# A change to a kernel

A Trainium2 kernel in raw Bass for eight cores. Each change is traced through the code before it is run; then its result is given, and at the end why.

## The inputs

From the reference program:

~~~python
kernel_name = 'mk_sandwich_d1_jaxref_2048_acc702'
def setup_inputs(seed: int = 0):
    np.random.seed(seed)
    _w = jnp.asarray
    def _L0_attn_setup():
        import jax, jax.numpy as jnp
        import numpy as np
        B, L, C, K = (4, 1024, 32, 64)
        key = jax.random.key(seed)
        k1, k2, k3, k4, k5 = jax.random.split(key, 5)
        scale = 1.0 / np.sqrt(K)
        return {'x': jax.random.normal(k1, (B, L, C * K), dtype=jnp.float32), 'Wqkv': jax.random.normal(k2, (C, K, 3 * K), dtype=jnp.float32) * scale, 'bqkv': jax.random.normal(k3, (C, 3 * K), dtype=jnp.float32) * 0.02, 'Wout': jax.random.normal(k4, (K, K), dtype=jnp.float32) * scale, 'bout': jax.random.normal(k5, (K,), dtype=jnp.float32) * 0.02}
    _L0_attn_in = _L0_attn_setup()
    def _L0_ffn_setup():
        import jax, jax.numpy as jnp
        import numpy as np
        DIM_IN = 2048
        DIM_HIDDEN = 8192
        key = jax.random.key(seed)
        k_x, k_g, k_u, k_d = jax.random.split(key, 4)
        s_in = 1.0 / np.sqrt(DIM_IN)
        s_hid = 1.0 / np.sqrt(DIM_HIDDEN)
        x = jax.random.normal(k_x, (4, 2048, DIM_IN), dtype=jnp.float32)
        w_gate = jax.random.uniform(k_g, (DIM_HIDDEN, DIM_IN), jnp.float32, -s_in, s_in)
        w_up = jax.random.uniform(k_u, (DIM_HIDDEN, DIM_IN), jnp.float32, -s_in, s_in)
        w_down = jax.random.uniform(k_d, (DIM_IN, DIM_HIDDEN), jnp.float32, -s_hid, s_hid)
        return {'x': x, 'w_gate': w_gate, 'w_up': w_up, 'w_down': w_down}
    _L0_ffn_in = _L0_ffn_setup()
    _d = {
        "L0_attn_x": _L0_attn_in["x"],
        "L0_attn_Wqkv": _L0_attn_in["Wqkv"],
        "L0_attn_bqkv": _L0_attn_in["bqkv"],
        "L0_attn_Wout": _L0_attn_in["Wout"],
        "L0_attn_bout": _L0_attn_in["bout"],
        "L0_ffn_w_gate": _L0_ffn_in["w_gate"],
        "L0_ffn_w_up": _L0_ffn_in["w_up"],
        "L0_ffn_w_down": _L0_ffn_in["w_down"],
    }
    _x0 = _d["L0_attn_x"]
    _d["L0_attn_x"] = jax.random.normal(jax.random.fold_in(jax.random.key(seed), 1), (4, 4096, 2048), dtype=_x0.dtype)
    del _x0
    return _d
~~~

## The kernel

This version passes the check below.

~~~python
import numpy as np
import concourse.bass as bass
import concourse.mybir as mybir
from concourse.bass_utils import run_bass_kernel_spmd
F32 = mybir.dt.float32
BF16 = mybir.dt.bfloat16
AF = mybir.ActivationFunctionType
ALU = mybir.AluOpType
NCORES = 8
D = 2048
HID = 8192
TOK = 2048
TS = 64
NS = TOK // TS
STEPS = 8
NG = NS * STEPS
W = 512
SPW = W // TS
NW = TOK // W
NHT = HID // 128
NFT = D // 128
NDT = D // 128
EPS = 1e-5
INV = 1.0 / D
G0 = 70
GRP = 192
GU = 2 * NHT
WSLOTS = GRP // 3
FIRST = -2 * STEPS
END = G0 + NW * WSLOTS + 7
RING = 5
CAST_SEMS = 8
LNK = {3: 2, 2: 4, 1: 6}
G1 = G0 - 1
G2 = (G1 + 3) // 4 * 4
def window_slot(g):
    if g < G0 or g >= G0 + NW * WSLOTS:
        return None, None
    return (g - G0) // WSLOTS, (g - G0) % WSLOTS
def groups_of(g):
    w, m = window_slot(g)
    return [] if w is None else [(p, w, 3 * m + p) for p in range(3)]
def weighed_in(g):
    return g + 2 if g < G1 else g + 1
def context_in(g):
    return g + 3 if g < G1 else g + 2
def steps_in(slot_of, g):
    return [n for n in (g - 3, g - 2, g - 1) if 0 <= n < NG and slot_of(n) == g]
def es_buffer(g):
    return g % 4 if g < G2 else (g - G2) % 3
def es_users():
    prev = {}
    held = {}
    for g in range(NG):
        prev[g] = held.get(es_buffer(g))
        held[es_buffer(g)] = g
    return prev
def ln_subchunk(ln, s):
    c = s + 2 if ln == 1 else s - 1
    return c if 0 <= c < NS else None
def stat_uses():
    n = {}
    for g in range(FIRST, END):
        s, k = divmod(g, STEPS)
        for ln in (3, 2, 1):
            c = ln_subchunk(ln, s)
            if k == LNK[ln] and c is not None:
                n[ln, c] = len(n)
    return n
def pool_order():
    out = []
    nxt = 4
    for n in range(GRP):
        while nxt < NS and n >= (26 + 9.5 * (nxt - 4) if nxt <= 10 else 83 + 15 * (nxt - 10)):
            out.append(("x", nxt))
            nxt += 1
        out.append(("w", n))
    return out + [("x", s) for s in range(nxt, NS)]
def build_program():
    nc = bass.Bass("TRN2", target_bir_lowering=False)
    xH = nc.dram_tensor("xH", [NS * 128, NFT * TS], F32, kind="ExternalInput").ap()
    wgT = nc.dram_tensor("wgH", [HID, D], F32, kind="ExternalInput").ap()
    wuT = nc.dram_tensor("wuH", [HID, D], F32, kind="ExternalInput").ap()
    wdT = nc.dram_tensor("wdH", [HID, D], F32, kind="ExternalInput").ap()
    wqkv_d = nc.dram_tensor("wqkv", [128, 48 * 128], F32, kind="ExternalInput").ap()
    wout_d = nc.dram_tensor("wout4", [128, 128], F32, kind="ExternalInput").ap()
    bias_d = nc.dram_tensor("bias8", [8, 1024], F32, kind="ExternalInput").ap()
    ind_d = nc.dram_tensor("ind", [24, W], F32, kind="ExternalInput").ap()
    ident_d = nc.dram_tensor("ident", [128, 128], F32, kind="ExternalInput").ap()
    bo_d = nc.dram_tensor("bo", [128, 1], F32, kind="ExternalInput").ap()
    wc = nc.dram_tensor("wc", [GRP * 128, D], BF16, kind="Internal").ap()
    x2w = nc.dram_tensor("x2w", [NS * 128, NFT * TS], BF16, kind="Internal").ap()
    yT = nc.dram_tensor("yT", [D, TOK], F32, kind="ExternalOutput").ap()
    x2v = x2w.rearrange("(s p) c -> p s c", p=128)
    yTv = yT.rearrange("(f p) tok -> p f tok", p=128)
    A_ = nc.alloc_sbuf_tensor
    wqkv_sb = A_("wqkv_sb", [128, 48 * 128], BF16)
    wout_sb = A_("wout_sb", [128, 128], BF16)
    ones_sb = A_("ones_sb", [128, 128], BF16)
    ident_sb = A_("ident_sb", [128, 128], BF16)
    ind_sb = A_("ind_sb", [24, W], BF16)
    brow_sb = A_("brow_sb", [24, 1024], BF16)
    bo_sb = A_("bo_sb", [128, 1], F32)
    cst_sb = A_("cst_sb", [128, 2], F32)
    nc.const_aps.register(F32, EPS, cst_sb.ap()[:, 0:1])
    nc.const_aps.register(F32, 1.0, cst_sb.ap()[:, 1:2])
    w_sb = [A_(f"w_sb{i}", [128, 16 * 128], BF16) for i in range(RING)]
    xs_sb = A_("xs_sb", [128, 6 * NFT * TS], BF16)
    xn1_sb = [A_(f"xn1_sb{i}", [128, NFT * TS], BF16) for i in range(2)]
    kd_sb = [A_(f"kd_sb{i}", [128, 32 * TS], BF16) for i in range(2)]
    q_sb = [A_(f"q_sb{i}", [128, 16 * TS], BF16) for i in range(2)]
    v_sb = [A_(f"v_sb{i}", [128, 16 * TS], BF16) for i in range(2)]
    es_sb = [A_(f"es_sb{i}", [128, 2 * 32 * TS], BF16) for i in range(3)]
    zs_sb = A_("zs_sb", [128, 2 * 16 * TS], BF16)
    zf_sb = [A_(f"zf_sb{i}", [128, 2 * TS], BF16) for i in range(2)]
    rz_sb = [A_(f"rz_sb{i}", [128, 2 * TS], BF16) for i in range(2)]
    u_sb = A_("u_sb", [128, 2 * TS], BF16)
    msq_sb = A_("msq_sb", [128, TS], F32)
    var_sb = A_("var_sb", [128, TS], F32)
    a_sb = A_("a_sb", [128, TS], BF16)
    b_sb = A_("b_sb", [128, TS], BF16)
    xn2_sb = [A_(f"xn2_sb{i}", [128, NFT * W], BF16) for i in range(2)]
    gated_sb = A_("gated_sb", [128, NHT * W], BF16)
    e1_sb = A_("e1_sb", [128, W], F32)
    m_sb = [A_(f"m_sb{i}", [128, W], BF16) for i in range(2)]
    sq4_sb = A_("sq4_sb", [128, W], BF16)
    mean4_sb = A_("mean4_sb", [128, W], F32)
    var4_sb = A_("var4_sb", [128, W], F32)
    a4_sb = A_("a4_sb", [128, W], BF16)
    b4_sb = A_("b4_sb", [128, W], BF16)
    P_ = nc.alloc_psum_tensor
    fps = [P_(f"fps{i}", [128, W], F32) for i in range(4)]
    cps = [P_(f"cps{i}", [128, W], F32) for i in range(2)]
    qps = P_("qps", [128, W], F32)
    sps = P_("sps", [128, W], F32)
    xs = xs_sb.ap().rearrange("p (r f t) -> p r f t", r=6, f=NFT)
    gated = gated_sb.ap()
    x2r = gated[:, 16 * W:32 * W]
    x2rv = x2r.rearrange("p (s f t) -> p f s t", s=SPW, f=NFT)
    stage = gated[:, 32 * W:64 * W].bitcast(F32)
    es_bufs = [b.ap() for b in es_sb] + [gated[:, 56 * W:64 * W]]
    def es4(g):
        return es_bufs[es_buffer(g)].rearrange("p (j e t) -> p j e t", j=2, e=32)
    def jt(t):
        return t.rearrange("p (j t) -> p j t", t=TS)
    def over_f(row, n=NFT):
        return row.unsqueeze(1).broadcast_to([128, n, row.shape[-1]])
    sem = {n: nc.alloc_semaphore(n) for n in (
        "wqkv_in", "wout_in", "ind_in", "ident_in", "bias_in", "bo_in", "brow_in", "x2r_in",
        "ffn_mm", "z_mm", "ctx_mm", "qkv_mm", "stat_mm", "y2stat_mm",
        "act_chain", "exp_done", "rz_done", "sig_done", "y2_done", "sq4_done", "qkv_out",
        "ao_done", "sq_done", "msq_done", "rstd_done", "mean4_done", "ex4_done", "rstd4_done",
        "const_done", "brow_done", "dve_chain", "s_done", "z_done", "u_done", "p_done", "pre_done",
        "t1_done", "gated_done", "var_done", "stat_free", "x2_done", "xn2_done", "xn1_done",
        "var4_done", "fin_done")}
    for i in range(4):
        for n in ("x_in", "x2_out", "y_out"):
            sem[f"{n}{i}"] = nc.alloc_semaphore(f"{n}{i}")
    for i in range(RING):
        sem[f"w_in{i}"] = nc.alloc_semaphore(f"w_in{i}")
    for i in range(CAST_SEMS):
        sem[f"cast{i}"] = nc.alloc_semaphore(f"cast{i}")
    use = stat_uses()
    prev_user = es_users()
    def w_source(i):
        if i < GU:
            src = wgT if i % 2 == 0 else wuT
            return src[(i // 2) * 128:(i // 2 + 1) * 128, :]
        dt, qr = divmod(i - GU, 4)
        r0 = (qr * 16 + dt) * 128
        return wdT[r0:r0 + 128, :]
    with nc.Block() as block:
        @block.gpsimd
        def _(p):
            def load_x(s):
                if s >= 4:
                    p.wait_ge(sem[f"x2_out{s % 4}"], 16 * (s // 4))
                    p.wait_ge(sem["xn2_done"], s - 3)
                p.dma_start(out=xs[:, s % 4, :, :], in_=xH[s * 128:(s + 1) * 128, :]
                            ).then_inc(sem[f"x_in{s % 4}"], 16)
            load_x(0)
            p.dma_start(out=wqkv_sb.ap(), in_=wqkv_d).then_inc(sem["wqkv_in"], 16)
            p.dma_start(out=wout_sb.ap(), in_=wout_d).then_inc(sem["wout_in"], 16)
            p.dma_start(out=ident_sb.ap(), in_=ident_d).then_inc(sem["ident_in"], 16)
            p.dma_start(out=ind_sb.ap(), in_=ind_d).then_inc(sem["ind_in"], 16)
            for s in (1, 2, 3):
                load_x(s)
            for kind, n in pool_order():
                if kind == "x":
                    load_x(n)
                    continue
                b = n % CAST_SEMS
                if n >= CAST_SEMS:
                    p.wait_ge(sem[f"cast{b}"], 16 * (n // CAST_SEMS))
                p.dma_start(out=wc[n * 128:(n + 1) * 128, :], in_=w_source(n)
                            ).then_inc(sem[f"cast{b}"], 16)
            for b in range(CAST_SEMS):
                p.wait_ge(sem[f"cast{b}"], 16 * (GRP // CAST_SEMS))
            for b in range(4):
                p.wait_ge(sem[f"x_in{b}"], 16 * (NS // 4))
        @block.sync
        def _(s):
            def load_w(n):
                b = n % RING
                i = n % GRP
                if n >= RING:
                    s.wait_ge(sem["ffn_mm"], n - RING + 1)
                if n < GRP:
                    s.wait_ge(sem[f"cast{i % CAST_SEMS}"], 16 * (i // CAST_SEMS + 1))
                s.dma_start(out=w_sb[b].ap(), in_=wc[i * 128:(i + 1) * 128, :]
                            ).then_inc(sem[f"w_in{b}"], 16)
            def spill(c):
                s.wait_ge(sem["x2_done"], c + 1)
                s.dma_start(out=x2v[:, c, :], in_=xs[:, c % 4, :, :]
                            ).then_inc(sem[f"x2_out{c % 4}"], 16)
            def residual(w):
                for b in range(4):
                    s.wait_ge(sem[f"x2_out{b}"], 16 * 2 * (w + 1))
                s.wait_ge(sem["ffn_mm"], GRP * (w + 1))
                s.dma_start(out=x2r.rearrange("p (s c) -> p s c", s=SPW),
                            in_=x2v[:, SPW * w:SPW * (w + 1), :]).then_inc(sem["x2r_in"], 16)
            def store(w, b):
                s.wait_ge(sem["fin_done"], 4 * w + b + 1)
                s.dma_start(out=yTv[:, 4 * b:4 * b + 4, w * W:(w + 1) * W],
                            in_=stage[:, b * 4 * W:(b + 1) * 4 * W]
                            .rearrange("p (f t) -> p f t", f=4)).then_inc(sem[f"y_out{b}"], 16)
            s.dma_start(out=gated[0:8, 0:2048].bitcast(F32), in_=bias_d).then_inc(sem["bias_in"], 16)
            s.dma_start(out=bo_sb.ap(), in_=bo_d).then_inc(sem["bo_in"], 16)
            s.wait_ge(sem["brow_done"], 1)
            for part in range(3):
                s.dma_start(out=brow_sb.ap()[8 * part:8 * part + 8, :],
                            in_=gated[0:8, (4 + part) * 1024:(5 + part) * 1024]
                            ).then_inc(sem["brow_in"], 16)
            for g in range(0, END + 6):
                c, k = divmod(g - 13, STEPS)
                if k == 0 and 0 <= c < NS:
                    spill(c)
                w, m = divmod(g - G0, WSLOTS)
                if 1 <= w <= NW and 5 <= m <= 8:
                    store(w - 1, m - 5)
                for _, ww, i in groups_of(g + 2):
                    n = GRP * ww + i
                    load_w(n)
                    if ww >= 1 and i == RING - 1:
                        residual(ww - 1)
                if g == G0 + NW * WSLOTS:
                    residual(NW - 1)
            s.wait_ge(sem["bo_in"], 16)
            s.wait_ge(sem["brow_in"], 48)
            s.wait_ge(sem["x2r_in"], 16 * NW)
            for b in range(RING):
                s.wait_ge(sem[f"w_in{b}"], 16 * len(range(b, GRP * NW, RING)))
            for b in range(4):
                s.wait_ge(sem[f"x2_out{b}"], 16 * (NS // 4))
                s.wait_ge(sem[f"y_out{b}"], 16 * NW)
        @block.tensor
        def _(t):
            def gate_up(w, i):
                n = GRP * w + i
                h = i // 2
                t.wait_ge(sem[f"w_in{n % RING}"], 16 * (n // RING + 1))
                if i == 0:
                    t.wait_ge(sem["xn2_done"], SPW * (w + 1))
                if i >= 4:
                    t.wait_ge(sem["t1_done" if i % 2 == 0 else "gated_done"], w * NHT + h - 1)
                elif w and i < 2:
                    t.wait_ge(sem["y2_done"], NDT * w - 1 + i)
                elif w:
                    t.wait_ge(sem["mean4_done" if i == 2 else "ex4_done"], w)
                elif i >= 2:
                    t.wait_ge(sem["rz_done"], G1)
                for ft in range(NFT):
                    mm = t.matmul(out=fps[(i + 2) % 4].ap(),
                                  lhsT=w_sb[n % RING].ap()[:, ft * 128:(ft + 1) * 128],
                                  rhs=xn2_sb[w % 2].ap()[:, ft * W:(ft + 1) * W],
                                  start=(ft == 0), stop=(ft == NFT - 1))
                mm.then_inc(sem["ffn_mm"], 1)
            def down(w, i):
                n = GRP * w + i
                dt, qr = divmod(i - GU, 4)
                t.wait_ge(sem[f"w_in{n % RING}"], 16 * (n // RING + 1))
                if dt == 0:
                    t.wait_ge(sem["gated_done"], w * NHT + 16 * (qr + 1))
                if qr == 0 and dt == 0:
                    t.wait_ge(sem["t1_done"], w * NHT + NHT - 1)
                elif qr == 0 and dt == 1:
                    t.wait_ge(sem["gated_done"], w * NHT + NHT - 1)
                elif qr == 0:
                    t.wait_ge(sem["y2_done"], w * NDT + dt - 1)
                for sh in range(16):
                    h = 16 * qr + sh
                    mm = t.matmul(out=fps[2 + dt % 2].ap(),
                                  lhsT=w_sb[n % RING].ap()[:, sh * 128:(sh + 1) * 128],
                                  rhs=gated[:, h * W:(h + 1) * W],
                                  start=(h == 0), stop=(h == NHT - 1))
                mm.then_inc(sem["ffn_mm"], 1)
            def y2_stats(w, dt):
                n = w * NDT + dt
                if dt == 0:
                    t.wait_ge(sem["t1_done"], (w + 1) * NHT)
                    t.wait_ge(sem["gated_done"], (w + 1) * NHT)
                t.wait_ge(sem["y2_done"], n + 1)
                t.matmul(out=fps[0].ap(), lhsT=ones_sb.ap(),
                         rhs=xn2_sb[w % 2].ap()[:, dt * W:(dt + 1) * W],
                         start=(dt == 0), stop=(dt == NDT - 1), skip_group_check=True)
                t.wait_ge(sem["sq4_done"], n + 1)
                t.matmul(out=fps[1].ap(), lhsT=ones_sb.ap(), rhs=sq4_sb.ap(),
                         start=(dt == 0), stop=(dt == NDT - 1), skip_group_check=True
                         ).then_inc(sem["y2stat_mm"], 1)
            def ffn(w, i):
                if i < GU:
                    gate_up(w, i)
                else:
                    down(w, i)
                if i == 0 and w:
                    y2_stats(w - 1, NDT - 1)
                if i >= GU + 5 and (i - GU - 5) % 4 == 0:
                    y2_stats(w, (i - GU - 5) // 4)
            def context(g):
                c, k = divmod(g, STEPS)
                if g == 0:
                    t.wait_ge(sem["wout_in"], 16)
                if k == 0 and c:
                    t.wait_ge(sem["ao_done"], c)
                if g < G1:
                    t.wait_ge(sem["p_done"], g + 1)
                else:
                    t.wait_ge(sem["pre_done"], g - G1 + 1)
                halves = (0, 1) if g < G1 else (0,)
                for b in (0, 1):
                    for j in halves:
                        for par in (0, 1):
                            mm = t.matmul(
                                out=jt(cps[b].ap()[64 * par:64 * par + 64, :]),
                                lhsT=wout_sb.ap()[:, 64 * par:64 * par + 64],
                                rhs=es4(g)[:, j, 16 * b + par:16 * b + 16:2, :],
                                start=(k == 0 and j == 0),
                                stop=(k == STEPS - 1 and j == halves[-1]),
                                tile_position=(0, 64 * par), skip_group_check=True)
                mm.then_inc(sem["ctx_mm"], 1)
            def sum_z(g):
                if g == 0:
                    t.wait_ge(sem["ident_in"], 16)
                if g >= 2:
                    t.wait_ge(sem["rz_done"], g - 1)
                t.wait_ge(sem["exp_done"], g + 1)
                for e in range(32):
                    mm = t.matmul(out=jt(fps[g % 2].ap()[:, 0:2 * TS]), lhsT=ident_sb.ap(),
                                  rhs=es4(g)[:, :, e, :], start=(e == 0), stop=(e == 31))
                mm.then_inc(sem["z_mm"], 1)
            def qkv(c, k):
                n = 8 * c + k
                if n == 0:
                    t.wait_ge(sem["wqkv_in"], 16)
                    t.wait_ge(sem["ind_in"], 16)
                    t.wait_ge(sem["brow_in"], 48)
                if k == 0:
                    t.wait_ge(sem["xn1_done"], c + 1)
                if n:
                    t.wait_ge(sem["qkv_out"], n)
                x = jt(xn1_sb[c % 2].ap())
                t.matmul(out=qps.ap(), lhsT=brow_sb.ap()[:, k * 128:(k + 1) * 128], rhs=ind_sb.ap(),
                         start=True, stop=False, skip_group_check=True)
                for i in range(8):
                    out = qps.ap()[:, i * TS:(i + 1) * TS]
                    if k < 4:
                        cp, r0 = 8 * (k // 2) + i, 64 * (k % 2)
                        mm = t.matmul(out=out,
                                      lhsT=wqkv_sb.ap()[r0:r0 + 64, cp * 128:(cp + 1) * 128],
                                      rhs=x[r0:r0 + 64, cp, :], start=False, stop=(i == 7),
                                      tile_position=(r0, 0), skip_group_check=True)
                    else:
                        j = 8 * (k - 4) + i
                        mm = t.matmul(out=out, lhsT=wqkv_sb.ap()[:, (16 + j) * 128:(17 + j) * 128],
                                      rhs=x[:, j % 16, :], start=False, stop=(i == 7),
                                      skip_group_check=True)
                mm.then_inc(sem["qkv_mm"], 1)
            def stats(ln, c):
                n = use[ln, c]
                r = 4 if ln == 3 else c % 4
                if n:
                    t.wait_ge(sem["stat_free"], n)
                t.wait_ge(sem["sq_done"], n + 1)
                for ft in range(NFT):
                    mm = t.matmul(out=sps.ap()[:, 0:2 * TS].rearrange("p (a t) -> p a t", a=2),
                                  lhsT=ones_sb.ap(), rhs=xs[:, r:6:5 - r, ft, :],
                                  start=(ft == 0), stop=(ft == NFT - 1))
                mm.then_inc(sem["stat_mm"], 1)
            t.wait_ge(sem["const_done"], 1)
            for g in range(FIRST, END):
                s, k = divmod(g, STEPS)
                for p, w, i in groups_of(g):
                    if p == 0:
                        ffn(w, i)
                for n in steps_in(context_in, g):
                    context(n)
                if 0 <= g - 1 < G1:
                    sum_z(g - 1)
                if 0 <= s + 1 < NS:
                    qkv(s + 1, k)
                for p, w, i in groups_of(g):
                    if p == 1:
                        ffn(w, i)
                for ln in (3, 2, 1):
                    c = ln_subchunk(ln, s)
                    if k == LNK[ln] and c is not None:
                        stats(ln, c)
                for p, w, i in groups_of(g):
                    if p == 2:
                        ffn(w, i)
                if g == G0 + NW * WSLOTS:
                    y2_stats(NW - 1, NDT - 1)
        @block.scalar
        def _(a):
            chain = [0]
            def act(**kw):
                a.activation(**kw).then_inc(sem["act_chain"], 1)
                chain[0] += 1
                a.wait_ge(sem["act_chain"], chain[0])
            def silu(w, i):
                n = w * NHT + i // 2
                e1 = e1_sb.ap()
                a.wait_ge(sem["ffn_mm"], GRP * w + i + 1)
                if n:
                    a.wait_ge(sem["sig_done"], n)
                act(out=e1, in_=fps[(i + 2) % 4].ap(), func=AF.Exp, scale=-1.0)
                act(out=e1, in_=e1, func=AF.Ln, bias=1.0)
                if n >= 2:
                    a.wait_ge(sem["gated_done"], n - 1)
                a.activation(out=m_sb[n % 2].ap(), in_=e1, func=AF.Exp, scale=-1.0
                             ).then_inc(sem["sig_done"], 1)
            def y2_out(w, dt):
                n = w * NDT + dt
                y = xn2_sb[w % 2].ap()[:, dt * W:(dt + 1) * W]
                a.wait_ge(sem["ffn_mm"], GRP * w + GU + 4 * dt + 4)
                a.activation(out=y, in_=fps[2 + dt % 2].ap(), func=AF.Copy
                             ).then_inc(sem["y2_done"], 1)
                a.wait_ge(sem["y2_done"], n + 1)
                if n:
                    a.wait_ge(sem["y2stat_mm"], n)
                a.activation(out=sq4_sb.ap(), in_=y, func=AF.Square).then_inc(sem["sq4_done"], 1)
            def ffn(w, i):
                if i < GU:
                    if i % 2 == 0:
                        silu(w, i)
                elif (i - GU) % 4 == 3:
                    y2_out(w, (i - GU) // 4)
            def moments4(w):
                a.wait_ge(sem["y2stat_mm"], NDT * (w + 1))
                if w:
                    a.wait_ge(sem["fin_done"], 4 * w)
                a.activation(out=mean4_sb.ap(), in_=fps[0].ap(), func=AF.Copy, scale=INV
                             ).then_inc(sem["mean4_done"], 1)
                a.activation(out=var4_sb.ap(), in_=fps[1].ap(), func=AF.Copy, scale=INV
                             ).then_inc(sem["ex4_done"], 1)
            def rstd4(w):
                a.wait_ge(sem["var4_done"], w + 1)
                act(out=var4_sb.ap(), in_=var4_sb.ap(), func=AF.Ln, bias=EPS)
                a.activation(out=a4_sb.ap(), in_=var4_sb.ap(), func=AF.Exp, scale=-0.5
                             ).then_inc(sem["rstd4_done"], 1)
            def mean_sq(ln, c):
                n = use[ln, c]
                a.wait_ge(sem["stat_mm"], n + 1)
                a.activation(out=msq_sb.ap(), in_=sps.ap()[:, 0:TS], func=AF.Square, scale=INV
                             ).then_inc(sem["msq_done"], 1)
            def rstd(ln, c):
                n = use[ln, c]
                a.wait_ge(sem["var_done"], n + 1)
                act(out=var_sb.ap(), in_=var_sb.ap(), func=AF.Ln, bias=EPS)
                a.activation(out=a_sb.ap(), in_=var_sb.ap(), func=AF.Exp, scale=-0.5
                             ).then_inc(sem["rstd_done"], 1)
            def squares(ln, c):
                n = use[ln, c]
                r = 4 if ln == 3 else c % 4
                if ln == 1:
                    a.wait_ge(sem[f"x_in{r}"], 16 * (c // 4 + 1))
                elif ln == 2:
                    a.wait_ge(sem["x2_done"], c + 1)
                else:
                    a.wait_ge(sem["ao_done"], c + 1)
                if n:
                    a.wait_ge(sem["stat_mm"], n)
                a.activation(out=xs[:, 5, :, :], in_=xs[:, r, :, :], func=AF.Square
                             ).then_inc(sem["sq_done"], 1)
            def attn_out(c):
                a.wait_ge(sem["ctx_mm"], STEPS * (c + 1))
                if c == 0:
                    a.wait_ge(sem["bo_in"], 16)
                else:
                    a.wait_ge(sem["x2_done"], c)
                a.activation(out=xs[:, 4, 0:8, :], in_=jt(cps[0].ap()), func=AF.Identity,
                             bias=bo_sb.ap()[:, 0:1])
                a.activation(out=xs[:, 4, 8:16, :], in_=jt(cps[1].ap()), func=AF.Identity,
                             bias=bo_sb.ap()[:, 0:1]).then_inc(sem["ao_done"], 1)
            def qkv_out(c, k):
                a.wait_ge(sem["qkv_mm"], 8 * c + k + 1)
                if k < 4:
                    dst = jt(kd_sb[c % 2].ap())[:, 16 * (k // 2) + k % 2:16 * (k // 2) + 16:2, :]
                elif k < 6:
                    dst = jt(q_sb[c % 2].ap()[:, (k - 4) * W:(k - 3) * W])
                else:
                    dst = jt(v_sb[c % 2].ap()[:, (k - 6) * W:(k - 5) * W])
                if c >= 2:
                    a.wait_ge(sem["u_done" if k >= 6 else "s_done"], STEPS * (c - 1))
                a.activation(out=dst, in_=jt(qps.ap()), func=AF.Copy).then_inc(sem["qkv_out"], 1)
            def inv_z(g):
                rz = rz_sb[g % 2].ap()
                if g < G1:
                    a.wait_ge(sem["z_mm"], g + 1)
                    z = fps[g % 2].ap()[:, 0:2 * TS]
                else:
                    a.wait_ge(sem["z_done"], g - G1 + 1)
                    z = zf_sb[g % 2].ap()
                if g >= 2:
                    a.wait_ge(sem["u_done"], g - 1)
                act(out=rz, in_=z, func=AF.Ln)
                a.activation(out=rz, in_=rz, func=AF.Exp, scale=-1.0).then_inc(sem["rz_done"], 1)
            def exp(g):
                es = es_bufs[es_buffer(g)]
                a.wait_ge(sem["s_done"], g + 1)
                a.activation(out=es, in_=es, func=AF.Exp, scale=0.125).then_inc(sem["exp_done"], 1)
            a.wait_ge(sem["const_done"], 2)
            for g in range(FIRST, END):
                s, k = divmod(g, STEPS)
                w, m = divmod(g - G0, WSLOTS)
                for p, ww, i in groups_of(g - 1):
                    if p == 2:
                        ffn(ww, i)
                for ln in (2, 1):
                    c = ln_subchunk(ln, s)
                    if k == LNK[ln] and c is not None:
                        squares(ln, c)
                for ln in (3, 2, 1):
                    c = ln_subchunk(ln, s)
                    if k == LNK[ln] + 1 and c is not None:
                        mean_sq(ln, c)
                if G1 <= g - 1 < NG:
                    inv_z(g - 1)
                if 0 <= g < NG:
                    exp(g)
                if 0 <= g - 1 < G1:
                    inv_z(g - 1)
                for ln in (3, 2, 1):
                    c = ln_subchunk(ln, s)
                    if k == LNK[ln] + 1 and c is not None:
                        rstd(ln, c)
                if 1 <= w <= NW and m == 0:
                    moments4(w - 1)
                if 1 <= w <= NW and m == 1:
                    rstd4(w - 1)
                c = ln_subchunk(3, s)
                if k == 1 and c is not None:
                    attn_out(c)
                    squares(3, c)
                for p, ww, i in groups_of(g):
                    if p < 2:
                        ffn(ww, i)
                if 0 <= s + 1 < NS:
                    qkv_out(s + 1, k)
        @block.vector
        def _(v):
            chain = [0]
            def link(op):
                op.then_inc(sem["dve_chain"], 1)
                chain[0] += 1
            def linked():
                v.wait_ge(sem["dve_chain"], chain[0])
            def scores(g):
                c, k = divmod(g, STEPS)
                if k == 0:
                    v.wait_ge(sem["qkv_out"], 8 * c + 6)
                if prev_user[g] is not None:
                    v.wait_ge(sem["ctx_mm"], prev_user[g] + 1)
                q = jt(q_sb[c % 2].ap())[:, 2 * k:2 * k + 2, :]
                kd = jt(kd_sb[c % 2].ap())
                v.tensor_tensor(out=es4(g), in0=q.unsqueeze(2).broadcast_to([128, 2, 32, TS]),
                                in1=kd.unsqueeze(1).broadcast_to([128, 2, 32, TS]), op=ALU.mult
                                ).then_inc(sem["s_done"], 1)
            def sum_z(g):
                es = es4(g)
                zs = zs_sb.ap().rearrange("p (j e t) -> p j e t", j=2, e=16)
                v.wait_ge(sem["exp_done"], g + 1)
                link(v.tensor_add(out=zs, in0=es[:, :, 0:16, :], in1=es[:, :, 16:32, :]))
                for n in (8, 4, 2):
                    linked()
                    link(v.tensor_add(out=zs[:, :, 0:n, :], in0=zs[:, :, 0:n, :],
                                      in1=zs[:, :, n:2 * n, :]))
                linked()
                v.wait_ge(sem["rz_done"], g - 1)
                v.tensor_add(out=jt(zf_sb[g % 2].ap()), in0=zs[:, :, 0, :], in1=zs[:, :, 1, :]
                             ).then_inc(sem["z_done"], 1)
            def weigh(g):
                c, k = divmod(g, STEPS)
                es = es4(g)
                if k == 0:
                    v.wait_ge(sem["qkv_out"], 8 * c + 8)
                if g:
                    v.wait_ge(sem["p_done"], g)
                v.wait_ge(sem["rz_done"], g + 1)
                v.tensor_mul(out=u_sb.ap(), in0=v_sb[c % 2].ap()[:, 2 * k * TS:(2 * k + 2) * TS],
                             in1=rz_sb[g % 2].ap()).then_inc(sem["u_done"], 1)
                v.wait_ge(sem["u_done"], g + 1)
                u = jt(u_sb.ap()).unsqueeze(2).broadcast_to([128, 2, 32, TS])
                v.tensor_tensor(out=es, in0=es, in1=u, op=ALU.mult).then_inc(sem["p_done"], 1)
                if g < G1:
                    return
                v.wait_ge(sem["p_done"], g + 1)
                v.tensor_add(out=es[:, 0, :, :], in0=es[:, 0, :, :], in1=es[:, 1, :, :]
                             ).then_inc(sem["pre_done"], 1)
            def gate_half(w, i):
                n = w * NHT + i // 2
                m = m_sb[n % 2].ap()
                v.wait_ge(sem["sig_done"], n + 1)
                v.tensor_mul(out=m, in0=m, in1=fps[(i + 2) % 4].ap()).then_inc(sem["t1_done"], 1)
            def up_half(w, i):
                h = i // 2
                n = w * NHT + h
                v.wait_ge(sem["t1_done"], n + 1)
                v.wait_ge(sem["ffn_mm"], GRP * w + i + 1)
                if w and h >= 32:
                    v.wait_ge(sem[f"y_out{(h - 32) // 8}"], 16 * w)
                if w == 0 and h < 16:
                    v.wait_ge(sem["brow_in"], 48)
                v.tensor_mul(out=gated[:, h * W:(h + 1) * W], in0=m_sb[n % 2].ap(),
                             in1=fps[(i + 2) % 4].ap()).then_inc(sem["gated_done"], 1)
            def variance(ln, c):
                n = use[ln, c]
                v.wait_ge(sem["msq_done"], n + 1)
                v.scalar_tensor_tensor(out=var_sb.ap(), in0=sps.ap()[:, TS:2 * TS], scalar=INV,
                                       in1=msq_sb.ap(), op0=ALU.mult, op1=ALU.subtract
                                       ).then_inc(sem["var_done"], 1)
            def shift(ln, c):
                n = use[ln, c]
                v.wait_ge(sem["rstd_done"], n + 1)
                v.scalar_tensor_tensor(out=b_sb.ap(), in0=sps.ap()[:, 0:TS], scalar=INV,
                                       in1=a_sb.ap(), op0=ALU.mult, op1=ALU.mult
                                       ).then_inc(sem["stat_free"], 1)
            def normalise(ln, c):
                n = use[ln, c]
                shift(ln, c)
                x = xs[:, c % 4, :, :]
                if ln == 3:
                    src = dst = xs[:, 4, :, :]
                elif ln == 2:
                    src = x
                    o = (c % SPW) * TS
                    dst = xn2_sb[c // SPW % 2].ap().rearrange("p (f t) -> p f t", f=NFT
                                                              )[:, :, o:o + TS]
                else:
                    src = x
                    dst = jt(xn1_sb[c % 2].ap())
                    if c >= 2:
                        v.wait_ge(sem["qkv_mm"], 8 * (c - 1))
                link(v.tensor_tensor(out=dst, in0=src, in1=over_f(a_sb.ap()), op=ALU.mult))
                v.wait_ge(sem["stat_free"], n + 1)
                linked()
                op = v.tensor_tensor(out=dst, in0=dst, in1=over_f(b_sb.ap()), op=ALU.subtract)
                if ln == 3:
                    link(op)
                    linked()
                    v.tensor_add(out=x, in0=x, in1=dst).then_inc(sem["x2_done"], 1)
                elif ln == 2:
                    op.then_inc(sem["xn2_done"], 1)
                else:
                    op.then_inc(sem["xn1_done"], 1)
            def variance4(w):
                t = e4
                v.wait_ge(sem["mean4_done"], w + 1)
                link(v.tensor_mul(out=t, in0=mean4_sb.ap(), in1=mean4_sb.ap()))
                v.wait_ge(sem["ex4_done"], w + 1)
                linked()
                v.tensor_sub(out=var4_sb.ap(), in0=var4_sb.ap(), in1=t
                             ).then_inc(sem["var4_done"], 1)
            def finish(w, b):
                y = xn2_sb[w % 2].ap()[:, b * 4 * W:(b + 1) * 4 * W]
                y3 = y.rearrange("p (f t) -> p f t", f=4)
                if b == 0:
                    v.wait_ge(sem["rstd4_done"], w + 1)
                    link(v.tensor_mul(out=b4_sb.ap(), in0=mean4_sb.ap(), in1=a4_sb.ap()))
                link(v.tensor_tensor(out=y3, in0=y3, in1=over_f(a4_sb.ap(), 4), op=ALU.mult))
                linked()
                link(v.tensor_tensor(out=y3, in0=y3, in1=over_f(b4_sb.ap(), 4), op=ALU.subtract))
                linked()
                v.wait_ge(sem["x2r_in"], 16 * (w + 1))
                v.tensor_tensor(
                    out=stage[:, b * 4 * W:(b + 1) * 4 * W]
                    .rearrange("p (f s t) -> p f s t", f=4, s=SPW),
                    in0=y.rearrange("p (f s t) -> p f s t", f=4, s=SPW),
                    in1=x2rv[:, 4 * b:4 * b + 4, :, :], op=ALU.add).then_inc(sem["fin_done"], 1)
            e4 = stage[:, 0:W]
            v.memset(ones_sb.ap(), 1.0).then_inc(sem["const_done"], 1)
            v.memset(cst_sb.ap()[:, 0:1], EPS)
            v.memset(cst_sb.ap()[:, 1:2], 1.0).then_inc(sem["const_done"], 1)
            b8 = gated[0:8, 0:2048].bitcast(F32)
            rest = gated[0:8, 2048:4096].bitcast(F32)
            part = [gated[0:8, (4 + i) * 1024:(5 + i) * 1024] for i in range(3)]
            v.wait_ge(sem["bias_in"], 16)
            link(v.tensor_copy(out=part[0], in_=b8))
            linked()
            link(v.tensor_sub(out=rest, in0=b8, in1=part[0]))
            linked()
            link(v.tensor_copy(out=part[1], in_=rest))
            linked()
            link(v.tensor_sub(out=rest, in0=rest, in1=part[1]))
            linked()
            v.tensor_copy(out=part[2], in_=rest).then_inc(sem["brow_done"], 1)
            for g in range(FIRST, END):
                s, k = divmod(g, STEPS)
                w, m = divmod(g - G0, WSLOTS)
                if G1 <= g - 1 < NG:
                    sum_z(g - 1)
                if 0 <= g < NG:
                    scores(g)
                for ln in (3, 2, 1):
                    c = ln_subchunk(ln, s)
                    if k == LNK[ln] + 1 and c is not None:
                        variance(ln, c)
                if 1 <= w <= NW and m == 1:
                    variance4(w - 1)
                for p, ww, i in groups_of(g - 1):
                    if i < GU and i % 2 == 1 and p >= 1:
                        up_half(ww, i)
                    elif i < GU and i % 2 == 0 and p == 2:
                        gate_half(ww, i)
                for n in steps_in(weighed_in, g):
                    weigh(n)
                for p, ww, i in groups_of(g):
                    if i < GU and i % 2 == 1 and p == 0:
                        up_half(ww, i)
                    elif i < GU and i % 2 == 0 and p < 2:
                        gate_half(ww, i)
                for ln in (3, 2, 1):
                    c = ln_subchunk(ln, s)
                    if k == LNK[ln] + 1 and c is not None:
                        normalise(ln, c)
                if 1 <= w <= NW and 2 <= m <= 5:
                    finish(w - 1, m - 2)
    return nc
_PROG = [None]
def _host_inputs(L0_attn_x, L0_attn_Wqkv, L0_attn_bqkv, L0_attn_Wout,
                 L0_attn_bout, L0_ffn_w_gate, L0_ffn_w_up, L0_ffn_w_down):
    xt = np.asarray(L0_attn_x, dtype=np.float32).reshape(-1, D)
    wgH = np.ascontiguousarray(
        np.asarray(L0_ffn_w_gate, np.float32).reshape(64, 128, 16, 128)
        .transpose(0, 3, 2, 1).reshape(HID, D))
    wuH = np.ascontiguousarray(
        np.asarray(L0_ffn_w_up, np.float32).reshape(64, 128, 16, 128)
        .transpose(0, 3, 2, 1).reshape(HID, D))
    wdH = np.ascontiguousarray(
        np.asarray(L0_ffn_w_down, np.float32).reshape(16, 128, 4, 16, 128)
        .transpose(2, 0, 4, 3, 1).reshape(HID, D))
    Wq = np.asarray(L0_attn_Wqkv, np.float32)
    qw = Wq[:, :, 0:64]
    kw = Wq[:, :, 64:128]
    vw = Wq[:, :, 128:192]
    kblk = np.zeros((128, 16, 128), np.float32)
    qblk = np.zeros((128, 16, 128), np.float32)
    vblk = np.zeros((128, 16, 128), np.float32)
    for cp in range(16):
        for par in (0, 1):
            r = slice(64 * par, 64 * par + 64)
            c = 2 * cp + par
            kblk[r, cp, 0:64] = kw[c]
            kblk[r, cp, 64:128] = kw[c]
            qblk[r, cp, r] = qw[c]
            vblk[r, cp, r] = vw[c]
    wqkv = np.ascontiguousarray(np.concatenate([kblk, qblk, vblk], axis=1).reshape(128, 48 * 128))
    Wo = np.asarray(L0_attn_Wout, np.float32)
    w2 = np.concatenate([Wo, Wo], axis=0)
    wout4 = np.ascontiguousarray(np.concatenate([w2, w2], axis=1))
    b3 = np.asarray(L0_attn_bqkv, np.float32).reshape(32, 3, 64)
    kb = np.concatenate([b3[:, 1, :]] * 2, axis=1).reshape(2, 8, 2, 128)
    kb = kb.transpose(0, 2, 1, 3).reshape(4, 8, 128)
    qb = b3[:, 0, :].reshape(2, 8, 128)
    vb = b3[:, 2, :].reshape(2, 8, 128)
    bias8 = np.ascontiguousarray(
        np.concatenate([kb, qb, vb], axis=0).transpose(1, 0, 2).reshape(8, 1024))
    ind = np.ascontiguousarray(
        np.concatenate([np.repeat(np.eye(8, dtype=np.float32), TS, axis=1)] * 3, axis=0))
    ident = np.eye(128, dtype=np.float32)
    bo = np.ascontiguousarray(
        np.concatenate([np.asarray(L0_attn_bout, np.float32)] * 2)[:, None])
    in_maps = []
    for i in range(NCORES):
        xs = xt[i * TOK:(i + 1) * TOK]
        xHc = np.ascontiguousarray(
            xs.reshape(NS, TS, NFT, 128).transpose(0, 3, 2, 1).reshape(NS * 128, NFT * TS))
        in_maps.append({
            "xH": xHc,
            "wgH": wgH, "wuH": wuH, "wdH": wdH,
            "wqkv": wqkv, "wout4": wout4, "bias8": bias8, "ind": ind, "ident": ident, "bo": bo,
        })
    return in_maps
def kernel(L0_attn_x, L0_attn_Wqkv, L0_attn_bqkv, L0_attn_Wout, L0_attn_bout,
           L0_ffn_w_gate, L0_ffn_w_up, L0_ffn_w_down):
    in_maps = _host_inputs(L0_attn_x, L0_attn_Wqkv, L0_attn_bqkv, L0_attn_Wout,
                           L0_attn_bout, L0_ffn_w_gate, L0_ffn_w_up,
                           L0_ffn_w_down)
    if _PROG[0] is None:
        _PROG[0] = build_program()
    res = run_bass_kernel_spmd(_PROG[0], in_maps, core_ids=list(range(NCORES)))
    parts = [np.asarray(r["yT"]).T for r in res.results]
    out = np.concatenate(parts, axis=0).reshape(4, 4096, D)
    return np.ascontiguousarray(out, dtype=np.float32)
~~~

## The check

Each version is built for the chip and then run in the instruction-level simulator with its race detector on. The run must end, and the outputs must be finite and agree with the reference within bounds. A version can fail by a data race, a semaphore race, a deadlock, NaN or inf, wrong values, a read of memory that it has not written, or a refusal by the build. The simulator fills memory that was never written with NaN and refuses most reads of bytes that still belong to an earlier tile.

## Change 1, to the kernel above

~~~diff
--- before.py
+++ after.py
@@ -26,6 +26,7 @@
 GRP = 192
 GU = 2 * NHT
 WSLOTS = GRP // 3
+GU_SLOTS = 39
 FIRST = -2 * STEPS
 END = G0 + NW * WSLOTS + 7
 RING = 5
@@ -37,9 +38,13 @@
     if g < G0 or g >= G0 + NW * WSLOTS:
         return None, None
     return (g - G0) // WSLOTS, (g - G0) % WSLOTS
+def first_group(m):
+    if m <= GU_SLOTS:
+        return m * GU // GU_SLOTS
+    return GU + (m - GU_SLOTS) * (GRP - GU) // (WSLOTS - GU_SLOTS)
 def groups_of(g):
     w, m = window_slot(g)
-    return [] if w is None else [(p, w, 3 * m + p) for p in range(3)]
+    return [] if w is None else [(i - first_group(m), w, i) for i in range(first_group(m), first_group(m + 1))]
 def weighed_in(g):
     return g + 2 if g < G1 else g + 1
 def context_in(g):
~~~

### Trace

1. Hunks, in order.
   - `GU_SLOTS = 39` is a new constant.
   - `first_group(m)` is new: it maps slot m to the first weight group of that slot, 128 gate/up groups over 39 slots and 64 down groups over 25.
   - `groups_of(g)` returns the groups from `first_group(m)` up to `first_group(m + 1)`, with p = i - first_group(m). It feeds the sync loads (`w_sb`, `w_in`), the tensor queue (`fps`, `ffn_mm`), ScalarE (`sig_done`) and VectorE (`t1_done`, `gated_done`). No buffer, shape or semaphore is added.

2. Values of `first_group`: m=0 gives 0; m=1 gives 128//39 = 3; m=2 gives 256//39 = 6; m=3 gives 384//39 = 9; m=4 gives 512//39 = 13. m=39 gives 128, and m=64 gives 128 + 25*64//25 = 192. Every index 0..191 appears exactly once. Slot 3 (g=73) holds i = 9, 10, 11, 12, so p runs 0..3. In the down part 64/25 = 2.56, so slots hold 2 or 3 groups.

3. Does every consumer handle p = 3?
   - Sync uses `for _, ww, i in groups_of(g + 2)`, so load 12 is issued.
   - Tensor tests only `if p == 0`, `if p == 1` and `if p == 2`. Group 12 is never multiplied.
   - ScalarE tests `if p == 2` on g-1 and `if p < 2` on g. `silu` for i=12 (h=6) is never issued.
   - VectorE runs `up_half` for odd i with `p >= 1` or `p == 0`, and `gate_half` for even i with `p == 2` or `p < 2`. i=12 is even with p=3, so `gate_half(0, 12)` is never issued.

4. First trips, slots 0 to 2: three groups each, identical to the earlier schedule. In slot 3, VectorE takes up 7 and gate 8 from the previous slot, then up 9 and gate 10. Tensor does 9, 10 and 11, giving `ffn_mm` = 12. Nothing departs before i=12.

5. Slot 4 (g=74) holds 13, 14, 15. Tensor reaches i=13 with h=6: `w_in3` needs 16*(13//5+1) = 48, met by loads 3, 8 and 13 (load 13 needs `ffn_mm` 9). It then needs `gated_done` >= 5, met by pairs 0..4. It writes `fps[3]`, and `ffn_mm` becomes 13.

6. VectorE at g=74: from slot 3, i=11 with p=2 runs `up_half`, giving `gated_done` = 6. `gate_half` has run for h=0..5, giving `t1_done` = 6. Next comes `up_half(0, 13)` with n=6 and `v.wait_ge(sem["t1_done"], n + 1)`, that is 7.

7. Could another increment supply the seventh? `t1_done` is incremented only in `gate_half`, and that sits on the VectorE queue. The next one, i=14, is issued after `up_half(13)` in the same loop. The Trainium skill's PSUM page describes the VectorE queue as strict FIFO, so the wait cannot be overtaken and never ends.

8. Do the others finish regardless? Tensor i=14 needs `t1_done` >= 6 and passes; i=15 needs `gated_done` >= 6 and passes, giving `ffn_mm` = 15. Group 16 needs `t1_done` >= 7 and blocks. ScalarE `silu(14)` has n=7 and waits for `sig_done` >= 7; only 6 silus ran, so it blocks too. Load 20 needs `ffn_mm` >= 16 and blocks sync.

9. Does the missing count open a race before the hang? `ffn_mm` lags the group index by one after 12, which makes the ring waits later rather than earlier. Load 18 into `w_sb[3]` waits for 14, reached after i=14, beyond the matmul of 13 that read the slot. Load 17 overwrites slot 2, which held weights 12 that nobody reads. `fps[0]` for i=14 was last read by gate 10 (`t1_done` 6), and `fps[1]` for i=15 by up 11 (`gated_done` 6). These accesses are ordered.

10. Is stale data read first? `fps[2]` for group 12 would be read only by `silu(12)` and `gate_half(12)`, neither of which exists. `m_sb[0]` would be read by up 13, which sits behind the blocked wait. No wrong value is consumed before the stop.

11. Build concerns: the tuples keep the form `(p, w, i)`, the indices stay below 192, and no operand shape changes. Nothing there suggests a refusal of an operand or of space.

12. Weighing: slot 3 of the first window has a fourth group that the tensor, scalar and vector loops all drop, and the vector queue then waits for `t1_done` = 7 with 6 the maximum. This holds on every schedule and comes before any output is stored. Slots later in the window with four groups would repeat the fault but are never reached. The forecast is a hang.

Verdict before the run: it deadlocks (chance of passing: 2 in 100).

### Result

The version deadlocked.

~~~text
DeadlockException: Deadlock detected!
simulate(): machine quiescent with 5 timeline(s) still parked — deadlock:
  Core 0: DVE waits for an instruction of its own.
  Core 0: DVE is stuck at I-30435 (EventSemaphore, just before kernel.py:629): t1_done (Sem136) is 6 and must be >= 7. DVE I-30440 (TensorTensor, kernel.py:619) would add 1, but comes 5 instructions after this wait, on the same engine; 229 more instructions would add to it.
  Core 0: ACT is stuck at I-24850 (EventSemaphore, just before kernel.py:422): sig_done (Sem117) is 6 and must be >= 7. ACT I-24856 (Activation, kernel.py:435) would add 1, but comes 6 instructions after this wait, on the same engine; 229 more instructions would add to it.
  Core 0: SP is stuck at I-605 (EventSemaphore, just before kernel.py:215): ffn_mm (Sem108) is 15 and must be >= 16. PE I-7024 (Matmult, kernel.py:278) would add 1, but comes 16 instructions after I-7008, where PE is stuck; 708 more instructions would add to it.
  Core 0: PL is stuck at I-296 (EventSemaphore, just before kernel.py:184): x2_out0 (Sem146) is 32 and must be >= 48. SP I-633 (DMACopy, kernel.py:219) would add 16, but comes 28 instructions after I-605, where SP is stuck; 5 more instructions would add to it.
  Core 0: PE is stuck at I-7008 (EventSemaphore, just before kernel.py:278): t1_done (Sem136) is 6 and must be >= 7. DVE I-30440 (TensorTensor, kernel.py:619) would add 1, but comes 5 instructions after I-30435, where DVE is stuck; 229 more instructions would add to it.
~~~

## Trying a fix

Step 3 found it: `first_group` puts four groups in slot 3, and `p == 2` on tensor, scalar and vector drops group 12. Hence `t1_done` and `sig_done` stop at 6, short of 7. All three tests must take `p >= 2`; an average of three groups per slot makes fours unavoidable.

~~~diff
--- before.py
+++ after.py
@@ -412,5 +412,5 @@
                         stats(ln, c)
                 for p, w, i in groups_of(g):
-                    if p == 2:
+                    if p >= 2:
                         ffn(w, i)
                 if g == G0 + NW * WSLOTS:
@@ -530,5 +530,5 @@
                 w, m = divmod(g - G0, WSLOTS)
                 for p, ww, i in groups_of(g - 1):
-                    if p == 2:
+                    if p >= 2:
                         ffn(ww, i)
                 for ln in (2, 1):
@@ -726,5 +726,5 @@
                     if i < GU and i % 2 == 1 and p >= 1:
                         up_half(ww, i)
-                    elif i < GU and i % 2 == 0 and p == 2:
+                    elif i < GU and i % 2 == 0 and p >= 2:
                         gate_half(ww, i)
                 for n in steps_in(weighed_in, g):
~~~

Every group is now issued once and in index order on each engine. The new risk is a cycle: tensor group i waits for the reader of i - 4, which may be the last group of the previous slot. VectorE issues that reader early in the same step, needing only tensor work of the step before. Casts behind `load_x`, ring waits and `y_out` waits keep margin. No buffer is added, so a pass is likely. Chance of passing: 90 in 100.

The patched version passed the check.

The run confirms that all groups are now issued and that no race or cycle appeared; the patched version was not run on a chip. It is a cure that adds no ordering beyond the original waits and keeps the 39 slots. "an average of three groups per slot makes fours unavoidable" is false: the starting kernel has that average and no fours; 128 groups over 39 slots force them. No hunk was tested alone.

## Why change 1 failed

The code decides the case: a wait that the earlier increments leave short, and that precedes every remaining increment of its semaphore in one instruction stream, cannot end. The strict FIFO that the Trainium skill's PSUM page gives for VectorE agrees, so a chip would hang too; that was not run. In the starting kernel, `range(3)` made p = 2 the last value, so the tests for 0, 1 and 2 left no group out.

The trace in hindsight. Step 9 leaves one point open when it calls its accesses ordered: loads 12 and 17 both write `w_sb[2]`, and the only wait for `w_in2` between them stood in the dropped matmul of group 12. The failing run reported only the deadlock. The patched version issues that matmul, and its wait with it.

Steps 3, 6 and 7 decided the case. Recounted, step 8 holds as well: load 20 needs 20 - 5 + 1 = 16, and groups 0 to 11 with 13 to 15 give 15. The trace did not follow the Pool queue, whose stop is a consequence of SP's.

The result bears out step 11, which saw no ground for a build refusal, since the program was built and simulated.

To carry over. When a change lets a schedule slot hold more items than before, check every queue's dispatch on the position within the slot (here `p == 2`) and run the first slot with the extra item through each engine.
